# A change to a kernel

A Trainium2 kernel in raw Bass. Each change is traced through the code before it is run; then its result is given, and at the end why.

## The inputs

From the reference program:

~~~python
kernel_name = 'mk_dlrm_tower_d1_rec_r8_0ac960'
~~~

The reference program's inputs, by name, type and shape:

~~~text
dense_ctx: float32 [512, 16]
ids: int32 [512, 39]
tbl_0: float32 [125000, 16]
tbl_1: float32 [1250, 16]
tbl_2: float32 [12500, 16]
tbl_3: float32 [1000, 16]
tbl_4: float32 [1250, 16]
tbl_5: float32 [1250, 16]
tbl_6: float32 [1000, 16]
tbl_7: float32 [1000, 16]
tbl_8: float32 [12500, 16]
tbl_9: float32 [1000, 16]
tbl_10: float32 [12500, 16]
tbl_11: float32 [12500, 16]
tbl_12: float32 [125000, 16]
tbl_13: float32 [12500, 16]
tbl_14: float32 [1250, 16]
tbl_15: float32 [125000, 16]
tbl_16: float32 [12500, 16]
tbl_17: float32 [1000, 16]
tbl_18: float32 [12500, 16]
tbl_19: float32 [125000, 16]
tbl_20: float32 [1000, 16]
tbl_21: float32 [12500, 16]
tbl_22: float32 [12500, 16]
tbl_23: float32 [1250, 16]
tbl_24: float32 [125000, 16]
tbl_25: float32 [12500, 16]
tbl_26: float32 [1000, 16]
tbl_27: float32 [1000, 16]
tbl_28: float32 [12500, 16]
tbl_29: float32 [1250, 16]
tbl_30: float32 [1250, 16]
tbl_31: float32 [125000, 16]
tbl_32: float32 [1000, 16]
tbl_33: float32 [125000, 16]
tbl_34: float32 [12500, 16]
tbl_35: float32 [125000, 16]
tbl_36: float32 [1250, 16]
tbl_37: float32 [1000, 16]
tbl_38: float32 [125000, 16]
W_top1: float32 [272, 512]
b_top1: float32 [512]
W_top2: float32 [512, 256]
b_top2: float32 [256]
W_top3: float32 [256, 1]
L0_rec_w0: float32 [39, 39, 128]
L0_rec_w1: float32 [39, 64, 128]
L0_rec_w2: float32 [39, 64, 128]
L0_rec_b0: float32 [128]
L0_rec_b1: float32 [128]
L0_rec_b2: float32 [128]
~~~

## The kernel

This version passes the check below. Parts that the changes do not touch are left out, as marked.

~~~python
import concourse.bass as bass
from concourse import mybir
from contextlib import ExitStack
BATCH, FIELDS, DIM = 512, 39, 16
PART = 128
OUT = 128
KEEP = OUT // 2
SUB = 32
N = DIM * SUB
CHUNKS = BATCH // SUB
BY = PART // SUB
GATHERS = -(-FIELDS // BY)
ROT = FIELDS // 2 + 1
ROT_PER_TILE = PART // FIELDS
T0 = -(-ROT // ROT_PER_TILE)
TURN = FIELDS + 1
ROWS0 = ROT_PER_TILE * TURN
LAST0 = (ROT - (T0 - 1) * ROT_PER_TILE) * TURN
T1 = -(-FIELDS // 2)
SKEW = 11
LAST = T1 - 1
TIMES = 5
LINES = TIMES * FIELDS
GT = 2
G0 = -(-T0 // GT)
G1 = T1 // GT
GROUPS = {0: G0, 1: G1, 2: G1}
KIND = {0: "vwww", 1: "vgwwvgwwvw", 2: "gvwgvwwvww"}
TAKEN = {0: (1, 0, 2, 3), 1: (2, 0, 1, 3, 6, 4, 5, 7, 9, 8), 2: (2, 1, 0, 5, 4, 3, 6, 8, 7, 9)}
WHOLE_SLOTS = 4
RAW_SLOTS = 2
PART_SLOTS = {"v": 2, "g": 2}
LAG = 2
SECTION = 4
EARLY = 3
SECTIONS = T1 // SECTION
STORES = 2 * BY
FOLDS = 3
FIRST_ROWS, FIRST_KEPT = 11, 2
H1, H2, DENSE = 512, 256, 16
DENSE_AT = (0, 32, 64)
DENSE_ROWS = DENSE_AT[-1] + DENSE
def tiles_of(layer, g):
    return range(GT * g, min(T0 if layer == 0 else T1 - 1, GT * g + GT))
def groups_of(layer, kind):
    return [g for g in range(GROUPS[layer]) if KIND[layer][g] in kind]
def whole_tiles(layer):
    return [t for g in groups_of(layer, "w") for t in tiles_of(layer, g)]
def split_tiles(layer):
    return [t for g in groups_of(layer, "vg") for t in tiles_of(layer, g)]
def tower(nc, A, fields, out):
    fp32, fp32r, i32 = mybir.dt.float32, mybir.dt.float32r, mybir.dt.int32
    ALU, ACT = mybir.AluOpType, mybir.ActivationFunctionType
    RELU = ACT.Relu
    with ExitStack() as ctx:
        def sb(name, shape, dt=fp32):
            return ctx.enter_context(nc.sbuf_tensor(name, shape, dt))
        def bank(name):
            return ctx.enter_context(nc.psum_tensor(name, [PART, N], fp32))
        def sem(name):
            return ctx.enter_context(nc.semaphore(name))
        W = {n: len(whole_tiles(n)) for n in range(3)}
        P0, P1, P2 = (len(split_tiles(n)) for n in range(3))
        PARTS = P0 + P1 + P2 + 2
# ... lines 65 to 68 left out
        bias = sb("bias", [PART, 3])
# ... lines 70 to 79 left out
        bc = [sb(f"bc{n}", [PART, T1, N]) for n in range(2)]
        whole = sb("whole", [PART, WHOLE_SLOTS, GT, N])
        raw = sb("raw", [PART, RAW_SLOTS, GT, N])
        high = {k: sb(f"high_{k}", [PART, PART_SLOTS[k], GT, N], fp32r) for k in "vg"}
        low = {k: sb(f"low_{k}", [PART, PART_SLOTS[k], GT, N], fp32r) for k in "vg"}
        stack_raw = sb("stack_raw", [PART, N])
        stack = sb("stack", [PART, N], fp32r)
        direct = [sb("direct01", [PART, N]), sb("direct2", [PART, N])]
        halves = [sb(f"sum{n}", [PART, n * SUB]) for n in (8, 4, 2)]
        logits = sb("logits", [PART, 2, BATCH])
        dense = logits[:, :, :].rearrange("p a b -> p (a b)")[:, 0:BATCH // PART * DENSE_ROWS].rearrange("p (j r) -> p j r", r=DENSE_ROWS)
        dense_parts = sb("dense_parts", [DENSE_ROWS, BATCH], fp32r)
        rows = bc[1][:, :, :].rearrange("p a n -> p (a n)").rearrange("p (t s) -> p t s", s=OUT)
        to_split = rows[:, 0:PARTS, :]
# ... lines 94 to 102 left out
        xk = [bank(f"xk{n}") for n in range(2)]
        left = bank("left")
        raw_bank = ctx.enter_context(nc.psum_tensor("raw_bank", [PART, GT, N], fp32))
# ... lines 106 to 121 left out
        gathered = [sem(f"gathered{n}") for n in range(2)]
# ... lines 123 to 129 left out
        bc_in = [[sem(f"bc_in{b}_{n}") for n in range(SECTIONS)] for b in range(2)]
        whole_ready = sem("whole_ready")
        whole_free = sem("whole_free")
        raw_ready = {k: sem(f"raw_ready_{k}") for k in "vg"}
        high_ready = {k: sem(f"high_ready_{k}") for k in "vg"}
        low_ready = {k: sem(f"low_ready_{k}") for k in "vg"}
        parts_free = {k: sem(f"parts_free_{k}") for k in "vg"}
        stack_ready = sem("stack_ready")
        stack_high = sem("stack_high")
        stack_low = sem("stack_low")
        stack_free = sem("stack_free")
        x_ready = [sem(f"x_ready{n}") for n in range(2)]
        d_ready = [sem(f"d_ready{n}") for n in range(3)]
        d_free = [sem(f"d_free{n}") for n in range(3)]
        folded = sem("folded")
        dense_zero = sem("dense_zero")
        dense_in = sem("dense_in")
        dense_t = sem("dense_t")
        dense_high = sem("dense_high")
        top_high = sem("top_high")
# ... lines 150 to 159 left out
        CHUNK_ROWS = LINES * N
        ROWS = (ROWS0, PART, PART)
        PHASES = range(1, CHUNKS)
        IN = range(CHUNKS)
        STEPS = [(0, 0), (1, 0), (0, 1), (2, 0), (0, 2), (1, 1)]
        STEPS += [(layer, p + 2 - layer) for p in PHASES for layer in range(3) if p + 2 - layer in IN]
        EACH = [(layer, c, g) for layer, c in STEPS for g in range(GROUPS[layer])]
        NO = {k: {x: n for n, x in enumerate(x for x in EACH if KIND[x[0]][x[2]] == k)} for k in "wvg"}
        WHOLE_NO = NO["w"]
        STACK_NO = {x: n for n, x in enumerate(x for x in STEPS if x[0])}
        FOLDED = [(0, 0), (1, 0), (0, 1), (0, 2), (1, 1)]
        FOLDED += [x for p in range(1, CHUNKS + 1) for x in ((2, p - 1), (0, p + 2), (1, p + 1)) if x[1] in IN]
        FOLD_NO = {x: n for n, x in enumerate(FOLDED)}
        PART_AT = {(layer, t): n for n, (layer, t) in enumerate((m, t) for m in range(3) for t in split_tiles(m))}
        WHOLE_AT = {(m, t): n for m in range(3) for n, t in enumerate(whole_tiles(m))}
        def wholes_to(layer, c):
            return max(WHOLE_NO[layer, c, h] for h in groups_of(layer, "w")) + 1
        def multiplied(engine, layer, c, g):
            for kind, ready in (("w", whole_ready), ("v", raw_ready["v"]), ("g", raw_ready["g"])):
                done = [NO[kind][layer, c, h] for h in groups_of(layer, kind) if h <= g]
                if done:
                    engine.wait_ge(ready, max(done) + 1)
        def turn_bank(c):
            return z[1] if c == 3 else z[2]
        def layer0_read(engine, c):
            multiplied(engine, 0, c, G0 - 1)
        def store_rows(queue, c, part):
            at, turns, again = c * CHUNK_ROWS, GATHERS * N, FIELDS * N
            first, width = (0, PART) if part == 0 else (PART // DIM, (GATHERS - PART // DIM) * DIM)
            for f in range(BY):
                if part and f == BY - 1:
                    width = (FIELDS - f * GATHERS - first) * DIM
                queue.dma_start(bass.AP(fields.tensor, at + f * turns + first * N, [[SUB, width], [again, TIMES], [1, SUB]]),
                                xt[0:width, part, None, f * SUB:(f + 1) * SUB].to_broadcast([width, TIMES, SUB])).then_inc(stored, 16)
        @block.sync
        def _(sp):
# ... lines 196 to 202 left out
            def store(c):
                sp.wait_ge(xt_ready, 2 * (c + 1))
                store_rows(sp, c, 0)
                if c:
                    store_rows(sp, c, 1)
                sp.wait_ge(stored, (c + 1) * 16 * STORES)
            def load_rotations(c):
# ... lines 210 to 214 left out
                for r in range(ROT_PER_TILE):
                    src = bass.AP(fields.tensor, at, [[N, TURN], [1, N]])
                    sp.dma_start(rep[r * TURN:(r + 1) * TURN, :], src).then_inc(rep_in, 16)
                if c > 1:
                    layer0_read(sp, c - 1)
# ... lines 220 to 222 left out
            def load_broadcasts(c, sections=range(SECTIONS)):
# ... lines 224 to 236 left out
                if c >= 2:
                    sp.wait_ge(stack_ready, STACK_NO[2, c - 2] + 1)
                for half in range(2):
                    src = bass.AP(fields.tensor, at + (SKEW * LAST % FIELDS) * N, [[N, KEEP], [1, N]])
                    sp.dma_start(bc[b][half * KEEP:(half + 1) * KEEP, LAST, :], src).then_inc(bc_in[b][SECTIONS - 1], 16)
            store(0)
            load_rotations(0)
# ... lines 244 to 255 left out
            multiplied(sp, 2, CHUNKS - 2, G1 - 1)
            sp.wait_ge(stack_ready, STACK_NO[2, CHUNKS - 2] + 1)
            sp.dma_start(wt1[:, :, :], A["W_top1"][0:2 * OUT, :].rearrange("(t p) n -> p t n", p=PART)).then_inc(top_in, 16)
            for row in DENSE_AT:
                sp.dma_start(wt1_dense[row:row + DENSE, :, :], A["W_top1"][2 * OUT:2 * OUT + DENSE, :].rearrange("p (a s) -> p a s", s=OUT)).then_inc(top_in, 16)
            sp.dma_start(wt2[:, :, :], A["W_top2"].rearrange("(t p) n -> p t n", p=PART)).then_inc(top_in, 16)
            sp.wait_ge(y_ready, 1)
# ... lines 263 to 265 left out
        def _(pool):
            pool.memset(dense[:, :, :], 0.0).then_inc(dense_zero, 1)
            pool.memset(ident[:, :], 0.0).then_inc(ident_zero, 1)
            pool.wait_ge(ident_zero, 1)
            pool.affine_select(out=ident[:, :], in_=ident[:, :], compare_op=ALU.not_equal, fill=1.0,
                               base=0, pattern=[[-1, PART]], channel_multiplier=1).then_inc(ident_ready, 1)
            pool.wait_ge(ids_in, 32)
            pool.tensor_tensor(rows_all[:, :, :], ids_all[:, :, :], base[:, None, :].to_broadcast([PART, CHUNKS, GATHERS]), ALU.add).then_inc(rows_ready, 1)
            pool.wait_ge(rows_ready, 1)
            def gather(c, columns=range(GATHERS)):
                if c >= 2:
                    pool.wait_ge(transposed, c - 1)
                for j in columns:
                    pool.indirect_dma_start(emb[c % 2][:, j * DIM:(j + 1) * DIM], None, A["tables"],
                                            bass.IndirectOffsetOnAxis(rows_all[:, c, j:j + 1], 0)).then_inc(gathered[c % 2], 16)
            def landed(c):
                pool.wait_ge(gathered[c % 2], (c // 2 + 1) * 16 * GATHERS)
            def landed_early(c):
                pool.wait_ge(gathered[c % 2], (c // 2 * GATHERS + EARLY) * 16)
            issued = {"folds": 0, "stacks": 0, "lows": 0}
            def own_done():
                if issued["folds"]:
                    pool.wait_ge(folded, FOLDS * issued["folds"])
                if issued["stacks"]:
                    pool.wait_ge(stack_low, issued["stacks"])
                if issued["lows"]:
                    pool.wait_ge(low_ready["g"], issued["lows"])
            def stack_part(layer, c):
                own_done()
                pool.wait_ge(stack_high, STACK_NO[layer, c] + 1)
                pool.tensor_tensor(stack[KEEP:PART, :], stack_raw[KEEP:PART, :], stack[KEEP:PART, :], ALU.subtract).then_inc(stack_low, 1)
                issued["stacks"] += 1
            def low_part(layer, c, i):
                k, m = NO["g"][layer, c, groups_of(layer, "g")[i]], ROWS[layer]
                own_done()
                issued["lows"] += 1
                pool.wait_ge(high_ready["g"], k + 1)
                pool.tensor_tensor(low["g"][0:m, k % PART_SLOTS["g"]], raw[0:m, k % RAW_SLOTS], high["g"][0:m, k % PART_SLOTS["g"]], ALU.subtract).then_inc(low_ready["g"], 1)
            def low_parts(layer, c):
                for i in range(len(groups_of(layer, "g"))):
                    low_part(layer, c, i)
            def fold(layer, c):
                n = FOLDS * FOLD_NO[layer, c]
                part = (slice(0, KEEP), slice(KEEP, PART), slice(0, PART))[layer]
                column = layer // 2
                src, width = direct[column], N // 2
                own_done()
                pool.wait_ge(d_ready[layer], c + 1)
                pool.tensor_tensor(halves[0][part, :], src[part, 0:width], src[part, width:2 * width], ALU.add).then_inc(d_free[layer], 1)
                pool.wait_ge(d_free[layer], c + 1)
                pool.tensor_tensor(halves[1][part, :], halves[0][part, 0:width // 2], halves[0][part, width // 2:width], ALU.add).then_inc(folded, 1)
                pool.wait_ge(folded, n + 1)
                pool.tensor_tensor(halves[2][part, :], halves[1][part, 0:width // 4], halves[1][part, width // 4:width // 2], ALU.add).then_inc(folded, 1)
                pool.wait_ge(folded, n + 2)
                pool.tensor_tensor(logits[part, column, c * SUB:(c + 1) * SUB], halves[2][part, 0:SUB], halves[2][part, SUB:2 * SUB], ALU.add).then_inc(folded, 1)
                issued["folds"] += 1
            for c in range(3):
                gather(c)
            landed(1)
            landed(2)
            fold(0, 0)
            low_parts(1, 0)
            stack_part(1, 0)
            own_done()
            gather(3)
            landed(3)
            fold(1, 0)
            low_parts(2, 0)
            fold(0, 1)
            stack_part(2, 0)
            own_done()
            gather(4, range(EARLY))
            landed_early(4)
            low_parts(1, 1)
            stack_part(1, 1)
            own_done()
            gather(4, range(EARLY, GATHERS))
            landed(4)
            fold(0, 2)
            fold(1, 1)
            for p in range(1, CHUNKS + 1):
                if p + 4 in IN:
                    own_done()
                    gather(p + 4, range(EARLY))
                    landed_early(p + 4)
                fold(2, p - 1)
                if p + 1 in IN:
                    low_parts(1, p + 1)
                if p + 4 in IN:
                    own_done()
                    gather(p + 4, range(EARLY, GATHERS))
                    landed(p + 4)
                if p + 1 in IN:
                    stack_part(1, p + 1)
                if p in IN:
                    low_parts(2, p)
                if p + 2 in IN:
                    fold(0, p + 2)
                if p + 1 in IN:
                    fold(1, p + 1)
                if p in IN:
                    stack_part(2, p)
        @block.scalar
        def _(act):
            act.dma_start(base[:, :], A["base"]).then_inc(ids_in, 16)
            for layer in range(3):
                act.dma_start(bias[:, layer:layer + 1], A[f"L0_rec_b{layer}"].rearrange("(s a) -> s a", a=1)).then_inc(small_in, 16)
            act.wait_ge(dense_zero, 1)
            for row in DENSE_AT:
# ... lines 375 to 379 left out
            def turned(c):
                act.wait_ge(transposed, c + 1)
                if c:
                    act.wait_ge(stored, c * 16 * STORES)
                rest = GATHERS * DIM - PART
                turn = turn_bank(c)
                act.activation(xt[:, 0, :], turn[:, 0:PART], ACT.Copy).then_inc(xt_ready, 1)
                act.activation(xt[0:rest, 1, :], turn[0:rest, PART:2 * PART], ACT.Copy).then_inc(xt_ready, 1)
            def left_factor(c):
                act.wait_ge(rep_in, (c + 1) * 16 * ROT_PER_TILE)
                layer0_read(act, c - 1)
                act.activation(left0, rep[:, :], ACT.Copy).then_inc(left_ready, 1)
            def high_parts(layer, c, first=0, end=GATHERS):
                for g in groups_of(layer, "vg")[first:end]:
                    kind = KIND[layer][g]
                    k, m, slots = NO[kind][layer, c, g], ROWS[layer], PART_SLOTS[kind]
                    src = raw_bank[0:m] if kind == "v" else raw[0:m, k % RAW_SLOTS]
                    act.wait_ge(raw_ready[kind], k + 1)
                    if k >= slots:
                        act.wait_ge(parts_free[kind], k + 1 - slots)
                    act.activation(high[kind][0:m, k % slots], src, ACT.Copy).then_inc(high_ready[kind], 1)
            def stack_part(layer, c):
                n = STACK_NO[layer, c]
                act.wait_ge(stack_ready, n + 1)
                if n:
                    act.wait_ge(stack_free, n)
                act.activation(stack[:, :], stack_raw[:, :], ACT.Copy).then_inc(stack_high, 1)
            def kept(layer):
                for half in range(2):
                    act.activation(xk[layer][half * KEEP:(half + 1) * KEEP, :], z[layer][0:KEEP, :], RELU, bias=bias[0:KEEP, layer:layer + 1]).then_inc(x_ready[layer], 1)
            def layer0_out(c):
                act.wait_ge(whole_free, wholes_to(0, c))
                if c:
                    act.wait_ge(d_free[0], c)
                else:
                    kept(0)
                act.activation(direct[0][0:KEEP, :], z[0][KEEP:OUT, :], RELU, bias=bias[KEEP:OUT, 0:1]).then_inc(d_ready[0], 1)
                if c:
                    act.wait_ge(stack_ready, STACK_NO[1, c - 1] + 1)
                    kept(0)
            def layer1_direct(c):
                act.wait_ge(stack_free, STACK_NO[1, c] + 1)
                if c:
                    act.wait_ge(d_free[1], c)
                act.activation(direct[0][KEEP:OUT, :], z[1][KEEP:OUT, :], RELU, bias=bias[KEEP:OUT, 1:2]).then_inc(d_ready[1], 1)
            def layer1_kept(c):
                if c:
                    act.wait_ge(stack_ready, STACK_NO[2, c - 1] + 1)
                kept(1)
            def layer2_out(c):
                act.wait_ge(stack_free, STACK_NO[2, c] + 1)
                if c:
                    act.wait_ge(d_free[2], c)
                act.activation(direct[1][:, :], z[2][:, :], RELU, bias=bias[:, 2:3]).then_inc(d_ready[2], 1)
            act.wait_ge(small_in, 48)
            act.wait_ge(dense_t, 1)
            act.activation(dense_parts[:, :], dense_bank[0:DENSE_ROWS, :], ACT.Copy).then_inc(dense_high, 1)
            act.wait_ge(w0_ready, 2)
            act.activation(w_high[0:ROWS0, 0:P0, :], to_split[0:ROWS0, 0:P0, :], ACT.Copy).then_inc(w_high_ready, 1)
            act.wait_ge(split_in, 16)
# ... lines 440 to 464 left out
            for p in range(1, CHUNKS + 1):
# ... lines 466 to 470 left out
                if p == CHUNKS:
                    act.wait_ge(top_in, 80)
                    act.wait_ge(stack_free, STACK_NO[1, CHUNKS - 1] + 1)
                    act.activation(wt1_parts, wt1_dense, ACT.Copy).then_inc(top_high, 1)
                layer2_out(p - 1)
                if p + 1 in IN:
                    high_parts(1, p + 1, 0, 2)
                if p + 3 in IN:
                    turned(p + 3)
                if p + 1 in IN:
                    high_parts(1, p + 1, 2)
                    stack_part(1, p + 1)
                if p in IN:
                    high_parts(2, p, 0, 2)
                if p + 2 in IN:
                    layer0_out(p + 2)
                if p in IN:
                    high_parts(2, p, 2, 3)
                if p + 1 in IN:
                    layer1_direct(p + 1)
                if p in IN:
                    high_parts(2, p, 3)
                if p + 3 in IN:
                    left_factor(p + 3)
                if p in IN:
                    stack_part(2, p)
                if p + 1 in IN:
                    layer1_kept(p + 1)
            act.wait_ge(small_top_in, 48)
            act.wait_ge(whole_free, len(WHOLE_NO))
            for m in range(H1 // PART):
                act.wait_ge(h1_done, m + 1)
                act.activation(h1[:, m, :], h1_banks[m], RELU, bias=bt1[:, m:m + 1]).then_inc(h1_ready, 1)
            for m in range(H2 // PART):
                act.wait_ge(h2_done, m + 1)
                act.activation(h2[:, m, :], z[1 + m][:, :], RELU, bias=bt2[:, m:m + 1]).then_inc(h2_ready, 1)
            act.wait_ge(y_done, 1)
            act.activation(y, xk[0][0:1, :], ACT.Copy).then_inc(y_ready, 1)
        @block.vector
        def _(dve):
            dve.wait_ge(w0_in, 48)
            nc.vector.tensor_tensor(w[0][0:ROWS0, :, :], w[0][0:ROWS0, :, :], w0_rev[0:ROWS0, 0:W[0], :], ALU.add).then_inc(w0_ready, 1)
            nc.vector.tensor_tensor(to_split[0:ROWS0, 0:P0, :], to_split[0:ROWS0, 0:P0, :], w0_rev[0:ROWS0, W[0]:T0, :], ALU.add).then_inc(w0_ready, 1)
            dve.wait_ge(w_high_ready, 1)
            dve.wait_ge(w0_ready, 2)
            nc.vector.tensor_tensor(w_low[0:ROWS0, 0:P0, :], to_split[0:ROWS0, 0:P0, :], w_high[0:ROWS0, 0:P0, :], ALU.subtract).then_inc(w_low_ready, 1)
            dve.wait_ge(split_in, 16)
            dve.wait_ge(w_high_ready, 2)
            nc.vector.tensor_tensor(w_low[:, P0:PARTS, :], to_split[:, P0:PARTS, :], w_high[:, P0:PARTS, :], ALU.subtract).then_inc(w_low_ready, 1)
            lower = slice(DENSE_AT[1], DENSE_AT[1] + DENSE)
            dve.wait_ge(dense_high, 1)
            nc.vector.tensor_tensor(dense_parts[lower, :], dense_bank[lower, :], dense_parts[lower, :], ALU.subtract).then_inc(dense_ready, 1)
            pending = []
            def low_part(layer, c, g):
                k, m, slots = NO["v"][layer, c, g], ROWS[layer], PART_SLOTS["v"]
                dve.wait_ge(high_ready["v"], k + 1)
                nc.vector.tensor_tensor(low["v"][0:m, k % slots], raw_bank[0:m], high["v"][0:m, k % slots], ALU.subtract).then_inc(low_ready["v"], 1)
            def lows(age):
                for x in pending:
                    x[0] += 1
                while pending and pending[0][0] >= age:
                    low_part(*pending.pop(0)[1])
            def product(layer, c, g, left, right):
                m = ROWS[layer]
                if KIND[layer][g] == "v":
                    k = NO["v"][layer, c, g]
                    if k:
                        dve.wait_ge(low_ready["v"], k)
                    else:
                        dve.wait_ge(dense_ready, 1)
                    nc.vector.tensor_tensor(raw_bank[0:m], left, right, ALU.mult).then_inc(raw_ready["v"], 1)
                    pending.append([-1, (layer, c, g)])
                elif KIND[layer][g] == "g":
                    k = NO["g"][layer, c, g]
                    if k >= RAW_SLOTS:
                        dve.wait_ge(low_ready["g"], k + 1 - RAW_SLOTS)
                    nc.vector.tensor_tensor(raw[0:m, k % RAW_SLOTS], left, right, ALU.mult).then_inc(raw_ready["g"], 1)
                else:
                    n = WHOLE_NO[layer, c, g]
                    if n >= WHOLE_SLOTS:
                        dve.wait_ge(whole_free, n + 1 - WHOLE_SLOTS)
                    tiles = tiles_of(layer, g)
                    rows = LAST0 if layer == 0 and T0 - 1 in tiles else m
                    nc.vector.tensor_tensor(whole[0:rows, n % WHOLE_SLOTS, 0:len(tiles)], left, right, ALU.mult).then_inc(whole_ready, 1)
            def layer0(c):
                if c:
                    dve.wait_ge(left_ready, c)
                else:
                    dve.wait_ge(rep_in, 16 * ROT_PER_TILE)
                left = left0 if c else rep
                dve.wait_ge(rot_first, (c + 1) * 16)
                for g in range(G0):
                    if g == 1:
                        dve.wait_ge(rot_rest, (c + 1) * 16)
                    tiles = tiles_of(0, g)
                    m = LAST0 if T0 - 1 in tiles else ROWS0
                    product(0, c, g, rot[0:m, tiles[0]:tiles[-1] + 1, :], left[0:m, None, :].to_broadcast([m, len(tiles), N]))
                    lows(LAG)
            def fields_layer(layer, c):
                b, x = c % 2, xk[layer - 1]
                dve.wait_ge(x_ready[layer - 1], 2 * (c + 1))
                for g in range(G1):
                    if layer == 1 and g % (SECTION // GT) == 0:
                        n = g // (SECTION // GT)
                        dve.wait_ge(bc_in[b][n], (c // 2 + 1) * (16 if n < SECTIONS - 1 else 48))
                    tiles = tiles_of(layer, g)
                    product(layer, c, g, bc[b][:, tiles[0]:tiles[-1] + 1, :], x[:, None, :].to_broadcast([PART, len(tiles), N]))
                    lows(LAG)
                n = STACK_NO[layer, c]
                if n:
                    dve.wait_ge(stack_low, n)
                nc.vector.tensor_tensor(stack_raw[:, :], bc[b][:, LAST, :], x[:, :], ALU.mult).then_inc(stack_ready, 1)
                lows(LAG)
            for layer, c in STEPS:
                if layer:
                    fields_layer(layer, c)
                else:
                    layer0(c)
            lows(-2)
            dve.wait_ge(top_high, 1)
            lower = slice(DENSE_AT[2], DENSE_AT[2] + DENSE)
            nc.vector.tensor_tensor(wt1_parts[lower, :, :], wt1_dense[lower, :, :], wt1_parts[lower, :, :], ALU.subtract).then_inc(top_parts, 1)
        @block.tensor
        def _(pe):
            def transposes(c):
                pe.wait_ge(gathered[c % 2], (c // 2 + 1) * 16 * GATHERS)
                if c:
                    pe.wait_ge(xt_ready, 2 * c)
                if c == 3:
                    pe.wait_ge(x_ready[1], 2)
                    pe.wait_ge(d_ready[1], 1)
                elif c > 3:
                    pe.wait_ge(d_ready[2], c - 3)
                turn = turn_bank(c)
                nc.tensor.transpose(turn[:, 0:PART], emb[c % 2][:, 0:PART], ident[:, :])
                rest = GATHERS * DIM - PART
                nc.tensor.transpose(turn[0:rest, PART:2 * PART], emb[c % 2][:, PART:PART + rest], ident[:, :]).then_inc(transposed, 1)
            def split_group(layer, c, g):
                kind, m = KIND[layer][g], ROWS[layer]
                k, slots = NO[kind][layer, c, g], PART_SLOTS[kind]
                pe.wait_ge(low_ready[kind], k + 1)
                for u, t in enumerate(tiles_of(layer, g)):
                    n, out_z = PART_AT[layer, t], z[layer][:, :]
                    first = t == GT * TAKEN[layer][0]
                    nc.tensor.matmul(out_z, w_high[0:m, n, :], high[kind][0:m, k % slots, u], start=first, stop=False)
                    nc.tensor.matmul(out_z, w_low[0:m, n, :], high[kind][0:m, k % slots, u], start=False, stop=False)
                    ins = nc.tensor.matmul(out_z, w_high[0:m, n, :], low[kind][0:m, k % slots, u], start=False, stop=False)
                ins.then_inc(parts_free[kind], 1)
            def whole_group(layer, c, g):
                k = WHOLE_NO[layer, c, g]
                pe.wait_ge(whole_ready, k + 1)
                for u, t in enumerate(tiles_of(layer, g)):
                    m = LAST0 if layer == 0 and t == T0 - 1 else ROWS[layer]
                    ins = nc.tensor.matmul(z[layer][:, :], w[layer][0:m, WHOLE_AT[layer, t], :], whole[0:m, k % WHOLE_SLOTS, u],
                                           start=(t == GT * TAKEN[layer][0]), stop=(layer == 0 and t == T0 - 1))
                ins.then_inc(whole_free, 1)
            def stacked(layer, c):
                n = PARTS - 3 + layer
                pe.wait_ge(stack_low, STACK_NO[layer, c] + 1)
                nc.tensor.matmul(z[layer][:, :], w_high[:, n, :], stack[:, :], start=False, stop=False)
                nc.tensor.matmul(z[layer][:, :], w_low[:, n, :], stack[:, :], start=False, stop=True).then_inc(stack_free, 1)
            def keep_busy(times):
                for _ in range(times):
                    nc.tensor.matmul(z[1][:, :], ident[:, :], w[1][:, 0:N // OUT, :], start=True, stop=True)
            def one_layer(layer, c):
                if c:
                    pe.wait_ge(d_ready[layer], c)
                    if layer < 2:
                        pe.wait_ge(x_ready[layer], 2 * c)
                if (layer, c) == (1, 1):
                    pe.wait_ge(xt_ready, 8)
                if layer == 2:
                    pe.wait_ge(xt_ready, 2 * min(CHUNKS, c + 4) if c else 6)
                for g in TAKEN[layer]:
                    if KIND[layer][g] == "w":
# ... lines 646 to 672 left out
            pe.wait_ge(top_parts, 1)
            pe.wait_ge(xt_ready, 2 * CHUNKS)
            pe.wait_ge(x_ready[0], 2 * CHUNKS)
            pe.wait_ge(d_ready[0], CHUNKS)
            for m in range(H1 // PART):
                nc.tensor.matmul(h1_banks[m], wt1_parts[:, m, :], dense_parts[:, :], start=True, stop=False)
            for at, width, last in ((0, BATCH - SUB, False), (BATCH - SUB, SUB, True)):
                pe.wait_ge(folded, FOLDS * (FOLD_NO[2, CHUNKS - 1 if last else CHUNKS - 2] + 1))
                if not last:
                    pe.wait_ge(folded, FOLDS * (FOLD_NO[1, CHUNKS - 2] + 1))
                for m in range(H1 // PART):
                    for t in range(2):
                        ins = nc.tensor.matmul(h1_banks[m][:, at:at + width], wt1[:, t, m * PART:(m + 1) * PART], logits[:, t, at:at + width],
                                               start=False, stop=(last and t == 1))
                    if last:
                        ins.then_inc(h1_done, 1)
            pe.wait_ge(x_ready[1], 2 * CHUNKS)
            pe.wait_ge(d_ready[1], CHUNKS)
            pe.wait_ge(d_ready[2], CHUNKS)
            for t in range(H1 // PART):
                pe.wait_ge(h1_ready, t + 1)
                for m in range(H2 // PART):
                    ins = nc.tensor.matmul(z[1 + m][:, :], wt2[:, t, m * PART:(m + 1) * PART], h1[:, t, :], start=(t == 0), stop=(t == H1 // PART - 1))
                    if t == H1 // PART - 1:
                        ins.then_inc(h2_done, 1)
            pe.wait_ge(stack_ready, len(STACK_NO))
            for t in range(H2 // PART):
                pe.wait_ge(h2_ready, t + 1)
                ins = nc.tensor.matmul(xk[0][0:1, :], wt3[:, t:t + 1], h2[:, t, :], start=(t == 0), stop=(t == H2 // PART - 1))
            ins.then_inc(y_done, 1)
def kernel(**inputs):
    import numpy as _np
    import concourse.bacc as _bacc
    from concourse import mybir as _mybir
    from concourse.bass_utils import run_bass_kernel_spmd as _run
    nc = _bacc.Bacc("TRN2", target_bir_lowering=False, num_devices=1)
    given = {k: _np.ascontiguousarray(v) for k, v in inputs.items()
             if k not in ("L0_rec_w0", "L0_rec_w1", "L0_rec_w2", "ids") and not k.startswith("tbl_")}
    tables = [_np.asarray(inputs[f"tbl_{f}"]) for f in range(FIELDS)]
    given["tables"] = _np.concatenate(tables, axis=0)
    starts = [0]
    for t in tables:
# ... lines 715 to 739 left out
    for name, a in given.items():
        arrays["in_" + name] = a
        aps[name] = nc.dram_tensor("in_" + name, a.shape, _mybir.dt.from_np(a.dtype), kind="ExternalInput").ap()
    fields = nc.dram_tensor("fields", (CHUNKS * LINES * N,), _mybir.dt.float32).ap()
    out = nc.dram_tensor("out_y", (BATCH, 1), _mybir.dt.float32, kind="ExternalOutput").ap()
# ... lines 745 to 748 left out
~~~

## The check

Each version is built for the chip and then run in the instruction-level simulator with its race detector on. The run must end, and the outputs must be finite and agree with the reference within bounds. A version can fail by a data race, a semaphore race, a deadlock, NaN or inf, wrong values, a read of memory that it has not written, or a refusal by the build. The simulator fills memory that was never written with NaN and refuses most reads of bytes that still belong to an earlier tile. The race detector takes semaphore waits and drains, with what follows from them, as order. Queue order serves between TensorE's matmuls and transposes, except in the row-tile case below; on another engine it does not order a compute instruction's write after an earlier compute instruction's read, whatever the distance. It also counts as data races, when nothing orders them, two engines on one PSUM bank and 32-partition quadrant, reads included; two matmuls from different row tiles of one tiling mode into one bank and quadrant; and two Pool instructions in which different Q7 cores both read or both write the same 16 partitions, the cores being counted from each operand's start partition. A wait on an engine's compute instruction covers its earlier compute instructions. Most reads of SBUF or PSUM bytes last written under another tensor's name are refused, padding included.

## Change 1, to the kernel above

~~~diff
--- before.py
+++ after.py
@@ -25,14 +25,14 @@
 G0 = -(-T0 // GT)
 G1 = T1 // GT
 GROUPS = {0: G0, 1: G1, 2: G1}
-KIND = {0: "vwww", 1: "vgwwvgwwvw", 2: "gvwgvwwvww"}
-TAKEN = {0: (1, 0, 2, 3), 1: (2, 0, 1, 3, 6, 4, 5, 7, 9, 8), 2: (2, 1, 0, 5, 4, 3, 6, 8, 7, 9)}
+KIND = {0: "vwww", 1: "vgwwvwgvww", 2: "gvwgvgwvww"}
+TAKEN = {0: (1, 0, 2, 3), 1: (0, 1, 2, 3, 4, 5, 6, 8, 7, 9), 2: (2, 1, 0, 3, 4, 6, 5, 8, 7, 9)}
 WHOLE_SLOTS = 4
 RAW_SLOTS = 2
 PART_SLOTS = {"v": 2, "g": 2}
 LAG = 2
+HALF_TILE_AT = 8
 SECTION = 4
-EARLY = 3
 SECTIONS = T1 // SECTION
 STORES = 2 * BY
 FOLDS = 3
@@ -84,7 +84,8 @@
         low = {k: sb(f"low_{k}", [PART, PART_SLOTS[k], GT, N], fp32r) for k in "vg"}
         stack_raw = sb("stack_raw", [PART, N])
         stack = sb("stack", [PART, N], fp32r)
-        direct = [sb("direct01", [PART, N]), sb("direct2", [PART, N])]
+        direct01 = [sb(f"direct01_{n}", [PART, N]) for n in range(2)]
+        direct2 = sb("direct2", [PART, N])
         halves = [sb(f"sum{n}", [PART, n * SUB]) for n in (8, 4, 2)]
         logits = sb("logits", [PART, 2, BATCH])
         dense = logits[:, :, :].rearrange("p a b -> p (a b)")[:, 0:BATCH // PART * DENSE_ROWS].rearrange("p (j r) -> p j r", r=DENSE_ROWS)
@@ -140,7 +141,8 @@
         stack_free = sem("stack_free")
         x_ready = [sem(f"x_ready{n}") for n in range(2)]
         d_ready = [sem(f"d_ready{n}") for n in range(3)]
-        d_free = [sem(f"d_free{n}") for n in range(3)]
+        d_free01 = sem("d_free01")
+        d_free2 = sem("d_free2")
         folded = sem("folded")
         dense_zero = sem("dense_zero")
         dense_in = sem("dense_in")
@@ -167,8 +169,8 @@
         NO = {k: {x: n for n, x in enumerate(x for x in EACH if KIND[x[0]][x[2]] == k)} for k in "wvg"}
         WHOLE_NO = NO["w"]
         STACK_NO = {x: n for n, x in enumerate(x for x in STEPS if x[0])}
-        FOLDED = [(0, 0), (1, 0), (0, 1), (0, 2), (1, 1)]
-        FOLDED += [x for p in range(1, CHUNKS + 1) for x in ((2, p - 1), (0, p + 2), (1, p + 1)) if x[1] in IN]
+        FOLDED = [("01", 0), ("01", 1)]
+        FOLDED += [x for p in range(1, CHUNKS + 1) for x in (("2", p - 1), ("01", p + 1)) if x[1] in IN]
         FOLD_NO = {x: n for n, x in enumerate(FOLDED)}
         PART_AT = {(layer, t): n for n, (layer, t) in enumerate((m, t) for m in range(3) for t in split_tiles(m))}
         WHOLE_AT = {(m, t): n for m in range(3) for n, t in enumerate(whole_tiles(m))}
@@ -278,92 +280,78 @@
                 for j in columns:
                     pool.indirect_dma_start(emb[c % 2][:, j * DIM:(j + 1) * DIM], None, A["tables"],
                                             bass.IndirectOffsetOnAxis(rows_all[:, c, j:j + 1], 0)).then_inc(gathered[c % 2], 16)
-            def landed(c):
-                pool.wait_ge(gathered[c % 2], (c // 2 + 1) * 16 * GATHERS)
-            def landed_early(c):
-                pool.wait_ge(gathered[c % 2], (c // 2 * GATHERS + EARLY) * 16)
-            issued = {"folds": 0, "stacks": 0, "lows": 0}
-            def own_done():
-                if issued["folds"]:
-                    pool.wait_ge(folded, FOLDS * issued["folds"])
-                if issued["stacks"]:
-                    pool.wait_ge(stack_low, issued["stacks"])
-                if issued["lows"]:
-                    pool.wait_ge(low_ready["g"], issued["lows"])
             def stack_part(layer, c):
-                own_done()
                 pool.wait_ge(stack_high, STACK_NO[layer, c] + 1)
-                pool.tensor_tensor(stack[KEEP:PART, :], stack_raw[KEEP:PART, :], stack[KEEP:PART, :], ALU.subtract).then_inc(stack_low, 1)
-                issued["stacks"] += 1
+                pool.tensor_tensor(stack[0:KEEP, :], stack_raw[0:KEEP, :], stack[0:KEEP, :], ALU.subtract).then_inc(stack_low, 1)
             def low_part(layer, c, i):
                 k, m = NO["g"][layer, c, groups_of(layer, "g")[i]], ROWS[layer]
-                own_done()
-                issued["lows"] += 1
                 pool.wait_ge(high_ready["g"], k + 1)
                 pool.tensor_tensor(low["g"][0:m, k % PART_SLOTS["g"]], raw[0:m, k % RAW_SLOTS], high["g"][0:m, k % PART_SLOTS["g"]], ALU.subtract).then_inc(low_ready["g"], 1)
-            def low_parts(layer, c):
-                for i in range(len(groups_of(layer, "g"))):
-                    low_part(layer, c, i)
-            def fold(layer, c):
-                n = FOLDS * FOLD_NO[layer, c]
-                part = (slice(0, KEEP), slice(KEEP, PART), slice(0, PART))[layer]
-                column = layer // 2
-                src, width = direct[column], N // 2
-                own_done()
-                pool.wait_ge(d_ready[layer], c + 1)
-                pool.tensor_tensor(halves[0][part, :], src[part, 0:width], src[part, width:2 * width], ALU.add).then_inc(d_free[layer], 1)
-                pool.wait_ge(d_free[layer], c + 1)
-                pool.tensor_tensor(halves[1][part, :], halves[0][part, 0:width // 2], halves[0][part, width // 2:width], ALU.add).then_inc(folded, 1)
+            def sums(n, src, column, c, read, read_to):
+                width = N // 2
+                pool.tensor_tensor(halves[0][:, :], src[:, 0:width], src[:, width:2 * width], ALU.add).then_inc(read, 1)
+                pool.wait_ge(read, read_to)
+                pool.tensor_tensor(halves[1][:, :], halves[0][:, 0:width // 2], halves[0][:, width // 2:width], ALU.add).then_inc(folded, 1)
                 pool.wait_ge(folded, n + 1)
-                pool.tensor_tensor(halves[2][part, :], halves[1][part, 0:width // 4], halves[1][part, width // 4:width // 2], ALU.add).then_inc(folded, 1)
+                pool.tensor_tensor(halves[2][:, :], halves[1][:, 0:width // 4], halves[1][:, width // 4:width // 2], ALU.add).then_inc(folded, 1)
                 pool.wait_ge(folded, n + 2)
-                pool.tensor_tensor(logits[part, column, c * SUB:(c + 1) * SUB], halves[2][part, 0:SUB], halves[2][part, SUB:2 * SUB], ALU.add).then_inc(folded, 1)
-                issued["folds"] += 1
+                pool.tensor_tensor(logits[:, column, c * SUB:(c + 1) * SUB], halves[2][:, 0:SUB], halves[2][:, SUB:2 * SUB], ALU.add).then_inc(folded, 1)
+            def fold01(c):
+                pool.wait_ge(d_ready[0], c + 1)
+                pool.wait_ge(d_ready[1], c + 1)
+                sums(FOLDS * FOLD_NO["01", c], direct01[c % 2], 0, c, d_free01, c + 1)
+            def fold2(c):
+                pool.wait_ge(d_ready[2], c + 1)
+                sums(FOLDS * FOLD_NO["2", c], direct2, 1, c, d_free2, c + 1)
             for c in range(3):
                 gather(c)
-            landed(1)
-            landed(2)
-            fold(0, 0)
-            low_parts(1, 0)
+            low_part(1, 0, 0)
+            gather(3, range(0, 2))
+            low_part(1, 0, 1)
+            gather(3, range(2, 5))
             stack_part(1, 0)
-            own_done()
-            gather(3)
-            landed(3)
-            fold(1, 0)
-            low_parts(2, 0)
-            fold(0, 1)
+            low_part(2, 0, 0)
+            gather(3, range(5, 8))
+            low_part(2, 0, 1)
+            gather(3, range(8, GATHERS))
+            low_part(2, 0, 2)
+            fold01(0)
             stack_part(2, 0)
-            own_done()
-            gather(4, range(EARLY))
-            landed_early(4)
-            low_parts(1, 1)
+            gather(4, range(0, 3))
+            low_part(1, 1, 0)
+            gather(4, range(3, 6))
+            low_part(1, 1, 1)
+            gather(4, range(6, 8))
             stack_part(1, 1)
-            own_done()
-            gather(4, range(EARLY, GATHERS))
-            landed(4)
-            fold(0, 2)
-            fold(1, 1)
+            gather(4, range(8, GATHERS))
+            fold01(1)
             for p in range(1, CHUNKS + 1):
-                if p + 4 in IN:
-                    own_done()
-                    gather(p + 4, range(EARLY))
-                    landed_early(p + 4)
-                fold(2, p - 1)
-                if p + 1 in IN:
-                    low_parts(1, p + 1)
-                if p + 4 in IN:
-                    own_done()
-                    gather(p + 4, range(EARLY, GATHERS))
-                    landed(p + 4)
-                if p + 1 in IN:
+                more, third, second = p + 4 in IN, p + 1 in IN, p in IN
+                if more:
+                    gather(p + 4, range(0, 3))
+                fold2(p - 1)
+                if third:
+                    low_part(1, p + 1, 0)
+                if more:
+                    gather(p + 4, range(3, 5))
+                if third:
+                    low_part(1, p + 1, 1)
+                if more:
+                    gather(p + 4, range(5, 6))
+                if third:
                     stack_part(1, p + 1)
-                if p in IN:
-                    low_parts(2, p)
-                if p + 2 in IN:
-                    fold(0, p + 2)
-                if p + 1 in IN:
-                    fold(1, p + 1)
-                if p in IN:
+                if second:
+                    low_part(2, p, 0)
+                    low_part(2, p, 1)
+                if more:
+                    gather(p + 4, range(6, 9))
+                if second:
+                    low_part(2, p, 2)
+                if more:
+                    gather(p + 4, range(9, GATHERS))
+                if third:
+                    fold01(p + 1)
+                if second:
                     stack_part(2, p)
         @block.scalar
         def _(act):
@@ -409,28 +397,28 @@
                     act.activation(xk[layer][half * KEEP:(half + 1) * KEEP, :], z[layer][0:KEEP, :], RELU, bias=bias[0:KEEP, layer:layer + 1]).then_inc(x_ready[layer], 1)
             def layer0_out(c):
                 act.wait_ge(whole_free, wholes_to(0, c))
+                if c >= 2:
+                    act.wait_ge(d_free01, c - 1)
+                if not c:
+                    kept(0)
+                act.activation(direct01[c % 2][0:KEEP, :], z[0][KEEP:OUT, :], RELU, bias=bias[KEEP:OUT, 0:1]).then_inc(d_ready[0], 1)
                 if c:
-                    act.wait_ge(d_free[0], c)
-                else:
-                    kept(0)
-                act.activation(direct[0][0:KEEP, :], z[0][KEEP:OUT, :], RELU, bias=bias[KEEP:OUT, 0:1]).then_inc(d_ready[0], 1)
-                if c:
-                    act.wait_ge(stack_ready, STACK_NO[1, c - 1] + 1)
+                    multiplied(act, 1, c - 1, G1 - 1)
                     kept(0)
             def layer1_direct(c):
                 act.wait_ge(stack_free, STACK_NO[1, c] + 1)
-                if c:
-                    act.wait_ge(d_free[1], c)
-                act.activation(direct[0][KEEP:OUT, :], z[1][KEEP:OUT, :], RELU, bias=bias[KEEP:OUT, 1:2]).then_inc(d_ready[1], 1)
+                if c >= 2:
+                    act.wait_ge(d_free01, c - 1)
+                act.activation(direct01[c % 2][KEEP:OUT, :], z[1][KEEP:OUT, :], RELU, bias=bias[KEEP:OUT, 1:2]).then_inc(d_ready[1], 1)
             def layer1_kept(c):
                 if c:
-                    act.wait_ge(stack_ready, STACK_NO[2, c - 1] + 1)
+                    multiplied(act, 2, c - 1, G1 - 1)
                 kept(1)
             def layer2_out(c):
                 act.wait_ge(stack_free, STACK_NO[2, c] + 1)
                 if c:
-                    act.wait_ge(d_free[2], c)
-                act.activation(direct[1][:, :], z[2][:, :], RELU, bias=bias[:, 2:3]).then_inc(d_ready[2], 1)
+                    act.wait_ge(d_free2, c)
+                act.activation(direct2[:, :], z[2][:, :], RELU, bias=bias[:, 2:3]).then_inc(d_ready[2], 1)
             act.wait_ge(small_in, 48)
             act.wait_ge(dense_t, 1)
             act.activation(dense_parts[:, :], dense_bank[0:DENSE_ROWS, :], ACT.Copy).then_inc(dense_high, 1)
@@ -474,22 +462,22 @@
                     act.activation(wt1_parts, wt1_dense, ACT.Copy).then_inc(top_high, 1)
                 layer2_out(p - 1)
                 if p + 1 in IN:
-                    high_parts(1, p + 1, 0, 2)
+                    high_parts(1, p + 1, 0, 3)
                 if p + 3 in IN:
                     turned(p + 3)
                 if p + 1 in IN:
-                    high_parts(1, p + 1, 2)
+                    high_parts(1, p + 1, 3)
                     stack_part(1, p + 1)
                 if p in IN:
                     high_parts(2, p, 0, 2)
                 if p + 2 in IN:
                     layer0_out(p + 2)
                 if p in IN:
-                    high_parts(2, p, 2, 3)
+                    high_parts(2, p, 2, 4)
                 if p + 1 in IN:
                     layer1_direct(p + 1)
                 if p in IN:
-                    high_parts(2, p, 3)
+                    high_parts(2, p, 4)
                 if p + 3 in IN:
                     left_factor(p + 3)
                 if p in IN:
@@ -566,21 +554,26 @@
                     m = LAST0 if T0 - 1 in tiles else ROWS0
                     product(0, c, g, rot[0:m, tiles[0]:tiles[-1] + 1, :], left[0:m, None, :].to_broadcast([m, len(tiles), N]))
                     lows(LAG)
+            def half_tile(layer, c):
+                b, n = c % 2, STACK_NO[layer, c]
+                if layer == 1:
+                    dve.wait_ge(bc_in[b][SECTIONS - 1], (c // 2 + 1) * 48)
+                if n:
+                    dve.wait_ge(stack_low, n)
+                nc.vector.tensor_tensor(stack_raw[:, :], bc[b][:, LAST, :], xk[layer - 1][:, :], ALU.mult).then_inc(stack_ready, 1)
+                lows(LAG)
             def fields_layer(layer, c):
                 b, x = c % 2, xk[layer - 1]
                 dve.wait_ge(x_ready[layer - 1], 2 * (c + 1))
                 for g in range(G1):
+                    if g == HALF_TILE_AT:
+                        half_tile(layer, c)
                     if layer == 1 and g % (SECTION // GT) == 0:
                         n = g // (SECTION // GT)
                         dve.wait_ge(bc_in[b][n], (c // 2 + 1) * (16 if n < SECTIONS - 1 else 48))
                     tiles = tiles_of(layer, g)
                     product(layer, c, g, bc[b][:, tiles[0]:tiles[-1] + 1, :], x[:, None, :].to_broadcast([PART, len(tiles), N]))
                     lows(LAG)
-                n = STACK_NO[layer, c]
-                if n:
-                    dve.wait_ge(stack_low, n)
-                nc.vector.tensor_tensor(stack_raw[:, :], bc[b][:, LAST, :], x[:, :], ALU.mult).then_inc(stack_ready, 1)
-                lows(LAG)
             for layer, c in STEPS:
                 if layer:
                     fields_layer(layer, c)
@@ -677,9 +670,9 @@
             for m in range(H1 // PART):
                 nc.tensor.matmul(h1_banks[m], wt1_parts[:, m, :], dense_parts[:, :], start=True, stop=False)
             for at, width, last in ((0, BATCH - SUB, False), (BATCH - SUB, SUB, True)):
-                pe.wait_ge(folded, FOLDS * (FOLD_NO[2, CHUNKS - 1 if last else CHUNKS - 2] + 1))
+                pe.wait_ge(folded, FOLDS * (FOLD_NO["2", CHUNKS - 1 if last else CHUNKS - 2] + 1))
                 if not last:
-                    pe.wait_ge(folded, FOLDS * (FOLD_NO[1, CHUNKS - 2] + 1))
+                    pe.wait_ge(folded, FOLDS * (FOLD_NO["01", CHUNKS - 1] + 1))
                 for m in range(H1 // PART):
                     for t in range(2):
                         ins = nc.tensor.matmul(h1_banks[m][:, at:at + width], wt1[:, t, m * PART:(m + 1) * PART], logits[:, t, at:at + width],
@@ -695,7 +688,7 @@
                     ins = nc.tensor.matmul(z[1 + m][:, :], wt2[:, t, m * PART:(m + 1) * PART], h1[:, t, :], start=(t == 0), stop=(t == H1 // PART - 1))
                     if t == H1 // PART - 1:
                         ins.then_inc(h2_done, 1)
-            pe.wait_ge(stack_ready, len(STACK_NO))
+            multiplied(pe, 1, CHUNKS - 1, G1 - 1)
             for t in range(H2 // PART):
                 pe.wait_ge(h2_ready, t + 1)
                 ins = nc.tensor.matmul(xk[0][0:1, :], wt3[:, t:t + 1], h2[:, t, :], start=(t == 0), stop=(t == H2 // PART - 1))
@@ -705,7 +698,7 @@
     import concourse.bacc as _bacc
     from concourse import mybir as _mybir
     from concourse.bass_utils import run_bass_kernel_spmd as _run
-    nc = _bacc.Bacc("TRN2", target_bir_lowering=False, num_devices=1)
+    nc = _bacc.Bacc("TRN2", target_bir_lowering=False, num_devices=1, dynamic_dma_scratch_size=8192)
     given = {k: _np.ascontiguousarray(v) for k, v in inputs.items()
              if k not in ("L0_rec_w0", "L0_rec_w1", "L0_rec_w2", "ids") and not k.startswith("tbl_")}
     tables = [_np.asarray(inputs[f"tbl_{f}"]) for f in range(FIELDS)]
~~~

### Trace

1. Hunks in order.
 - Constants: new `KIND` and `TAKEN` for layers 1 and 2; `HALF_TILE_AT = 8` added, `EARLY` dropped.
 - Buffers: `direct` becomes two `direct01` buffers and one `direct2`.
 - Semaphores: `d_free[0..2]` becomes `d_free01` and `d_free2`.
 - `FOLDED`: layers 0 and 1 are folded together.
 - Pool: `landed`, `landed_early` and `own_done` are gone; `stack_part` works on partitions 0:64; folds take all partitions; gathers are interleaved.
 - ACT: `multiplied(...)` replaces two `stack_ready` waits; `high_parts` slices move.
 - DVE: the stacked product moves before group 8.
 - PE: tail waits change. Builder: `dynamic_dma_scratch_size=8192`.

2. Counts. FIELDS is 39, so T0=7, T1=20, G0=4, G1=10, GATHERS=10. Layer 1 has v at 0,4,7; g at 1,6; w at 2,3,5,8,9. Layer 2 has v at 1,4,7; g at 0,3,5; w at 2,6,8,9. PARTS goes from 24 to 26. The stack weights stay at `PARTS - 3 + layer`, which is 24 and 25, the last two. `to_split` takes 26 of the 80 rows of `bc[1]`. `direct01` adds 2 KiB; other growth is small if the weight buffers follow PARTS, while the scratch request is 8192. No complete total can be formed.

3. Do the completion counters still match PE's order? Layer 1 `TAKEN` visits w as 2,3,5,8,9, v as 0,4,7, g as 1,6. Layer 2 visits w as 2,6,8,9, v as 1,4,7, g as 0,3,5. All rise, so `whole_free` and `parts_free` counts name the right slots. The start flag falls on tile 0 for layer 1 (a split group, whose first matmul has `start=first`) and tile 4 for layer 2 (whole). Each is first in its list.

4. Does removing `own_done` leave Pool instructions whose cores differ? The old stack part and fold(1) started at partition 64, other folds at 0. Now `stack[0:KEEP]`, `halves[n][:, :]`, `low["g"][0:m]`, `logits[:, column, ...]` and their inputs all start at 0. A given 16 partitions therefore always meets the same core. The Trainium skill's GPSIMD page warns of a read of what a different core wrote in the preceding instruction; with common starts no core differs. Same-core dependencies must still be checked.

5. Pool buffers. `halves[0]`: op 1 writes it and op 2 reads after `pool.wait_ge(read, read_to)`. The next fold's op 1 follows the earlier `wait_ge(folded, n + 1)`, which covers op 2. `halves[1]`: op 3, its reader, is covered by `wait_ge(folded, n + 2)`. `halves[2]`: op 4 reads it; the next fold's op 3 waits for that fold's op 2, and a wait on a compute instruction covers its engine's earlier compute instructions, op 4 included. All closed.

6. Fold numbering. Execution is 01:0, 01:1, then 2:0, 01:2, 2:1, 01:3, up to 2:13, 01:15, 2:14, 2:15. `FOLDED` lists the same. For p=1, `FOLD_NO["2",0]`=2, so n=6; the two earlier folds left `folded` at 6. PE's waits on 2:14 and 01:15 cover the first 480 columns, and 2:15 the rest.

7. Double buffer `direct01`. Chunk c writes `direct01[c % 2]` after `d_free01 >= c - 1`, reached by fold01(c-2), the last reader. For c=2 that is 1, from fold01(0). Chunks 0 and 1 meet unread buffers. fold01 waits for both `d_ready[0]` and `d_ready[1]`, so both halves are written. `direct2` waits `d_free2 >= c`. Closed.

8. Stack halves exchanged. ACT rounds all of `stack`; Pool then replaces 0:64 with the remainder, and 64:128 stays rounded. `bc[..., LAST]` is loaded identically for both halves and `kept` writes both halves of `xk` alike, so products agree in both halves. The matmuls use all 128 weight rows; with equal weight halves the sum is symmetric under the exchange. The host lines forming them are left out. Hazards: ACT rewrites `stack` after `stack_free`, DVE rewrites `stack_raw` after `stack_low`.

9. Does the earlier `stack_ready` lose an order? ACT rewrites `xk[0]` after DVE's layer 1, `xk[1]` after layer 2. Both waits became `multiplied(..., G1 - 1)`; group 9 is w in both layers, so `whole_ready` reaches the final product and covers the stack product before it. PE's final write to `xk[0]` uses the same wait for (1,15). SP's printed `stack_ready` wait guards only `bc[b][.., LAST]`, still read only by that product. The main section loads are in left-out lines of `load_broadcasts`. `half_tile` itself waits `bc_in` at 48 before its read.

10. DVE lag. A v product at g is lowered after g+2; spacings 0,4,7 and 1,4,7 allow that. For g=7 the half tile adds an aging call, so low follows group 8. The single `raw_bank` write waits `low_ready["v"] >= k`, whose producer has already been issued. The largest risk of a self-wait closes.

11. Phase p by hand for a cycle. ACT rounds 1:v0,g1,v4, turns p+3, rounds 1:g6,v7 and the stack, then 2:g0,v1, runs layer0_out(p+2), rounds 2:g3,v4, runs layer1_direct(p+1), then rounds 2:g5,v7. Rounding 1:g6 needs the previous 2:g5 freed; 1:v7 needs 1:v0; 2:g3 needs 1:g6; 2:g5 needs 2:g0; 2:v7 needs 2:v1. All are earlier in PE order. Layer0_out waits for DVE group 9, which needs whole group 2 freed, after PE's v0 and g1: both lows are already enabled. Pool's low of 2:g5 precedes fold01(p+1); ACT's high 2:g5 needs only fold01(p-1) through layer1_direct. No printed cycle appears.

12. Prologue. gather(3) now waits `transposed >= 2` before low_part(1,0,1). PE's transpose of chunk 1 needs `xt_ready >= 2`, an early event, but its place in the PE program is left out, as is the transpose placement inside `one_layer`. Layer0_out(2) needs fold01(0), which follows the lows of (2,0); the old fold(0,1) followed them too, and the old `d_free[0] >= 2` wait already required that.

13. Gather semaphores. gather(c+2) shares `gathered[c % 2]` with c, but first waits `transposed >= c + 1`; that transpose waited for all 160 increments of chunk c. Increments of different chunks cannot mix, so the removed `landed` waits leave no semaphore race, and `emb` is rewritten only after its transpose. Descriptor capacity at 8192 bytes: each gather is 128 rows. The Trainium skill warns that too many descriptors hang but states no figure for this size; this remains open.

14. Weighing. No race, numbering error or cycle appears in printed lines. Residual risks are, first, a hang from hidden PE placement, then the smaller descriptor scratch. The riskiest new access is ACT's rewrite of `xk` after the earlier stack product; `multiplied(act, 1, c - 1, G1 - 1)` closes it. The forecast is a pass.

Verdict before the run: it passes the check (chance of passing: 75 in 100).

### Result

The version passed the check. It also gave the right result on a Trainium2 chip.

## Why change 1 passed

A near version failed with a data race:

~~~text
PsumBankConflict: PSUM bank conflict (core 0): Activation WRITE(xk0) and the earlier DVE READ(xk0) both use PSUM bank 3, partitions 0-31, and nothing orders them: the earlier instruction is DVE instruction #60 and engine Activation is only synchronized with DVE instructions through #59.
Prior Instruction I-2933 : DVE TensorTensor wait:S[whole_free]>=18 out=[dt.float32@whole_set+1024:[[4096, 128], [1, 1024]]] in=[dt.float32@bc1_set+8192:[[10240, 128], [1, 1024]], dt.float32@xk0_set:[[512, 128], [0, 2], [1, 512]]] op=AluOpType.mult  update:S[whole_ready]++1
[cut]
~~~

From that version to this one:

~~~diff
--- before.py
+++ after.py
@@ -404,5 +404,5 @@
                 act.activation(direct01[c % 2][0:KEEP, :], z[0][KEEP:OUT, :], RELU, bias=bias[KEEP:OUT, 0:1]).then_inc(d_ready[0], 1)
                 if c:
-                    act.wait_ge(stack_ready, STACK_NO[1, c - 1] + 1)
+                    multiplied(act, 1, c - 1, G1 - 1)
                     kept(0)
             def layer1_direct(c):
@@ -413,5 +413,5 @@
             def layer1_kept(c):
                 if c:
-                    act.wait_ge(stack_ready, STACK_NO[2, c - 1] + 1)
+                    multiplied(act, 2, c - 1, G1 - 1)
                 kept(1)
             def layer2_out(c):
@@ -689,5 +689,5 @@
                     if t == H1 // PART - 1:
                         ins.then_inc(h2_done, 1)
-            pe.wait_ge(stack_ready, len(STACK_NO))
+            multiplied(pe, 1, CHUNKS - 1, G1 - 1)
             for t in range(H2 // PART):
                 pe.wait_ge(h2_ready, t + 1)
~~~

The easiest place to break was the rewrite of `xk`. DVE used to form `stack_raw` last, so `stack_ready` covered every read of `xk`. With `HALF_TILE_AT = 8` the stacked product comes before groups 8 and 9, which still read `x`. In `layer0_out`, `multiplied(act, 1, c - 1, G1 - 1)` waits for group 9 through `whole_ready`. That covers the earlier reads too.

The near version kept the `stack_ready` wait there. Its message names DVE #60. The operand `bc1_set+8192` is tile 16, so group 8 of layer 1, chunk 1. `whole_free>=18` gives n = 21, which is `WHOLE_NO[1, 1, 8]`. ACT was synchronized only through #59, the stacked product, while `kept(0)` rewrote `xk0`.

The deciding rule is in the message and in the check: two engines on one PSUM bank and quadrant need an order. The Trainium skill's PSUM page adds that such a collision is an error on the chip. The wait in `layer1_kept` closes the same gap for `xk[1]` after layer 2; a version failing there alone is not run. The PE wait was already sufficient, since the last stacked product is layer 2's and follows all of layer 1 on DVE.

The trace in hindsight. The forecast was right. Step 9 decided it: group 9 is a whole group in both layers, and its `whole_ready` count covers the stacked product and group 8.

Step 9 is false at "SP's printed `stack_ready` wait guards only": two such waits are printed. The second, `STACK_NO[2, CHUNKS - 2] + 1`, stands before the `wt1` load, beside `multiplied(sp, 2, CHUNKS - 2, G1 - 1)`. Its last sentence holds for layer 1 only: `half_tile` waits for `bc_in` under `if layer == 1:`, and layer 2 relies on that earlier wait.

Step 11 is false where ACT's rounding of 2:g5 "needs only fold01(p-1)". `layer0_out(p + 2)` stands earlier in ACT's stream and waits for `d_free01` at p + 1, which is fold01(p). Pool issues that fold in phase p - 1, before its low of 2:g5, so no cycle follows.

Step 8 rested on equal weight halves formed in left-out lines. Step 12 left open PE's transpose placement, and steps 2 and 13 the space total and the 8192-byte scratch. The pass settles these for this version in the simulator; the chip's right result also shows that it ran there.

To carry over. When an instruction whose semaphore stands for "all reads of this bank are done" moves earlier in its engine's stream, check each wait on it against the reads now issued after it, and see whether the bank's next writer waits for the last of them.
